# A change to a kernel

A Trainium2 kernel in raw Bass. Each change is traced through the code before it is run; then its result is given, and at the end why.

## The inputs

From the reference program:

~~~python
kernel_name = 'mk_xattn_ffn_d1_seqx_r4_57d4df'
~~~

The reference program's inputs, by name, type and shape:

~~~text
x: float32 [16, 112, 256]
ctx_1024: float32 [16, 375, 256]
mask_BxS2_ik0: int32 [16, 375]
L0_xattn_Wq: float32 [256, 256]
L0_xattn_bq: float32 [256]
L0_xattn_Wk: float32 [256, 256]
L0_xattn_bk: float32 [256]
L0_xattn_Wv: float32 [256, 256]
L0_xattn_bv: float32 [256]
L0_xattn_Wo: float32 [256, 256]
L0_xattn_bo: float32 [256]
L0_ffn_router_w: float32 [256, 8]
L0_ffn_w1: float32 [8, 256, 512]
L0_ffn_w2: float32 [8, 512, 256]
~~~

## The kernel

This version passes the check below. Parts that the changes do not touch are left out, as marked.

~~~python
from contextlib import ExitStack
import concourse.bass as bass
from concourse import mybir
F32 = mybir.dt.float32
F32R = mybir.dt.float32r
I32 = mybir.dt.int32
ALU = mybir.AluOpType
ACT = mybir.ActivationFunctionType
AX = mybir.AxisListType
P = 128
B, S, D = 16, 112, 256
C = 375
CP = C + 1
H, DK = 16, 16
E, F = 8, 512
KD = D // P
KF = F // P
KT = 3
CT = C // KT
PAIRS = H // 2
# ... lines 21 to 23 left out
GB = 4
NG = B // GB
SG = GB * S
# ... lines 27 to 36 left out
R_MASK, R_MAX, ROWS = 96, 98, 100
A1 = 64
VM = A1 + 2 * DK + 1
VW = VM + 1
OW = 2 * DK + 1
# ... lines 42 to 45 left out
N_FILLS = 10
LOOPS = (B - 6) // 2
class Batch:
    def __init__(self, i, off):
        self.i, self.off = i, off
        self.par, self.turn, self.n = off % 2, i + off // 2, 2 * i + off
    def after(self, k):
        return Batch(self.i, self.off + k)
def xattn_moe_kernel(nc, x_rows, x_tiles, ctx_t, mask, wq_t, wk_t, wv_t, wo_t, bq, bk, bv, bo,
                     router_w, w1, w2, out):
    ctx = ExitStack()
    with ctx:
        def sem(name):
            return ctx.enter_context(nc.semaphore(name))
# ... lines 60 to 74 left out
        rw_raw = sb("router_raw", [P, KD, E])
        rwh = sb("router_hi", [P, KD, E], F32R)
        rwl = sb("router_lo", [P, KD, E], F32R)
        bv_b = sb("bv_b", [P, D])
        bo_b = sb("bo_b", [P, D])
        bq_c = sb("bq_c", [P, KD])
        bk_c = sb("bk_c", [P, KD])
        mask_c = sb("mask_c", [2, 2])
        stats = sb("stats", [P, B, 6])
        moments = sb("moments", [P, B, 2])
        std = sb("std", [P, B])
        rstd = sb("rstd", [P, B])
        pos = sb("gate_pos", [P, NT, E])
        eps_c = sb("eps_c", [P, 1])
        w1_raw = sb("w1_raw", [P, KD, F])
        w2_raw = sb("w2_raw", [P, KF, D])
        wraw = [w1_raw[:, 0:2, 0:256], w1_raw[:, 0:2, 256:512], w2_raw[:, 0:2, :], w2_raw[:, 2:4, :]]
# ... lines 92 to 111 left out
        ks = [sb(f"k_stack{p}", [P, PAIRS, CP], F32R) for p in range(2)]
        qs = [sb(f"q_stack{p}", [P, PAIRS, 2 * S], F32R) for p in range(2)]
        vf = sb("v_f32", [CT, KT, D])
        vs = [sb(f"v_stack{p}", [CT, KT, PAIRS, VW], F32R) for p in range(2)]
        q_hl_at = cursor["at"]
        pf = [sb(f"probs_f32{p}", [CT, KT, 4 * S]) for p in range(2)]
        ph = [sb(f"probs_hi{p}", [CT, KT, 4 * S], F32R) for p in range(2)]
        pl = [sb(f"probs_lo{p}", [CT, KT, 4 * S], F32R) for p in range(2)]
        ot_at = cursor["at"]
        ot = [sb(f"out_t{n}", [VM, 4 * S]) for n in range(QUADS)]
        neg_max = sb("neg_max", [S, H])
        mx_h = sb("max_hi", [H, S], F32R)
        mx_l = sb("max_lo", [H, S], F32R)
        rsum = sb("rsum", [S, H])
        ah = sb("attn_rows", [S, D])
        al = sb("attn_rows_by_lo", [S, D])
        attn_end = cursor["at"]
        cursor["at"] = q_hl_at
        qh = [sb(f"q_hi{p}", [P, KD, SG], F32R) for p in range(2)]
        ql = [sb(f"q_lo{p}", [P, KD, SG], F32R) for p in range(2)]
        xr = sb("x_rows_sb", [S, B, D])
        assert cursor["at"] <= ot_at
        cursor["at"] = ot_at
        qf = sb("q_f32", [P, KD, SG])
        assert cursor["at"] <= ot_at + 2 * 4 * S * 4
        cursor["at"] = attn_start
        x2 = sb("x2", [P, NT, D])
        assert cursor["at"] <= attn_start + 6 * KD * CP * 4, "x2 lies where the context's parts were"
# ... lines 140 to 144 left out
        xn2 = sb("xn2", [P, NT, D])
# ... lines 146 to 152 left out
        assert cursor["top"] <= nc.sbuf_usable_end, (cursor, nc.sbuf_usable_end)
        ps = ctx.enter_context(nc.psum_tensor("ps", [P, 8, 512], F32))
        k_scratch = [nc.dram_tensor(f"k_scratch{p}", [KD, H // KD, PARTS, DK, CP], F32).ap() for p in range(2)]
        q_scratch = nc.dram_tensor("q_scratch", [KD, H // KD, PARTS, DK, T], F32).ap()
        aw_in = [sem(f"aw_in{n}") for n in range(4)]
        ctx_in = [sem(f"ctx_in{p}") for p in range(2)]
        k_written = [sem(f"k_written{p}") for p in range(2)]
# ... lines 160 to 167 stand in the diff
            "wh_ready", "wl_ready", "rw_ready"))
        ch_ready, cl_ready, keep_ready, mrow_ready = (sem(n) for n in (
            "ch_ready", "cl_ready", "keep_ready", "mrow_ready"))
        kproj_done, kf_ready, kh_ready, kl_ready = (sem(n) for n in (
            "kproj_done", "kf_ready", "kh_ready", "kl_ready"))
        vproj_done, vf_ready, vh_ready, vl_ready = (sem(n) for n in (
            "vproj_done", "vf_ready", "vh_ready", "vl_ready"))
        smax_done, max_read, maxt_done, mx_ready = (sem(n) for n in (
            "smax_done", "max_read", "maxt_done", "mx_ready"))
        st_done, pf_ready, ph_ready, pl_even, pl_odd, pv_done = (sem(n) for n in (
            "st_done", "pf_ready", "ph_ready", "pl_even", "pl_odd", "pv_done"))
        ot_ready, ott_done, rsum_ready, o_read, an_ready, at_done = (sem(n) for n in (
            "ot_ready", "ott_done", "rsum_ready", "o_read", "an_ready", "at_done"))
        th_ready, tl_ready = (sem(n) for n in (
            "th_ready", "tl_ready"))
        stats_ready, mom_ready, std_ready, rstd_ready, xn_ready = (sem(n) for n in (
            "stats_ready", "mom_ready", "std_ready", "rstd_ready", "xn_ready"))
        xt_done, xh_ready, xl_ready = (sem(n) for n in (
            "xt_done", "xh_ready", "xl_ready"))
        qproj_done, qf_ready, qh_ready, ql_ready = (sem(n) for n in (
            "qproj_done", "qf_ready", "qh_ready", "ql_ready"))
        xb_ready, oproj_done, resid_added, chain_step, xn2_ready = (sem(n) for n in (
            "xb_ready", "oproj_done", "resid_added", "chain_step", "xn2_ready"))
        ft_done, fh_ready, fl_ready, route_done = (sem(n) for n in (
            "ft_done", "fh_ready", "fl_ready", "route_done"))
        logits_read, shifted_ready, gate_exp = (sem(n) for n in (
            "logits_read", "shifted_ready", "gate_exp"))
        ew_ready, h_done, hf_ready, hh_ready, hl_ready = (sem(n) for n in (
            "ew_ready", "h_done", "hf_ready", "hh_ready", "hl_ready"))
        y_done, y_added, out_written = (sem(n) for n in (
            "y_done", "y_added", "out_written"))
        v_rows = vf[:, :, :].rearrange("p k (h a d) -> p (k h) a d", a=2, d=DK)
        def v_part(b, part):
            cols = vs[b.par][:, :, :, :].rearrange("p k h n -> p (k h) n")
            return cols[:, :, DK * part:DK * part + A1 + DK].rearrange(
                "p h (a d) -> p h a d", d=DK)[:, :, 0::A1 // DK, :]
        def group(t, g):
# ... lines 205 to 208 left out
        def has(b):
            return not isinstance(b.n, int) or 0 <= b.n < B
        @block.sync
        def _(sp):
            def load_ctx(b):
                if not early(b, 2):
                    sp.wait_ge(ch_ready, b.n - 1)
                    sp.wait_ge(cl_ready, b.n - 1)
                    sp.wait_ge(keep_ready, b.n - 1)
                for k in range(KD):
                    sp.dma_start(c_raw[b.par][:, k, 0:C], ctx_t[k, :, bass.ds(b.n, 1), :]
                                 .rearrange("p a n -> p (a n)")).then_inc(ctx_in[b.par], 16)
                sp.dma_start(m_raw[b.par][:, 0:C], mask[bass.ds(b.n, 1), :].to_broadcast([P, C]))\
                    .then_inc(ctx_in[b.par], 16)
            def write_keys(b):
                sp.wait_ge(kh_ready, b.n + 1)
                sp.wait_ge(kl_ready, b.n + 1)
                for c, src in enumerate((kh, kh, kl)):
                    for t in range(KD):
                        sp.dma_start(k_scratch[b.par][t, :, c, :, :], src[:, t, :].bitcast(F32))\
                            .then_inc(k_written[b.par], 16)
            def stack_half(b, f):
# ... lines 231 to 234 left out
                pairs = slice(f * PAIRS // 2, (f + 1) * PAIRS // 2)
                sp.dma_start(ks[b.par][0:R_MASK, pairs, :].bitcast(F32),
                             k_scratch[b.par][f].rearrange("(q a) c d n -> (a c d) q n", a=2))\
                    .then_inc(stacked[b.par][f], 16)
                for a in range(2):
                    sp.dma_start(qs[b.par][48 * a:48 * a + 48, pairs, S * a:S * a + S].bitcast(F32),
# ... lines 241 to 243 left out
                sp.dma_start(ks[b.par][R_MASK:R_MASK + 2, pairs, :].bitcast(F32),
                             m_row[b.par][:, :].bitcast(F32).rearrange("p (a n) -> p a n", a=1)
                             .to_broadcast([2, PAIRS // 2, CP])).then_inc(stacked[b.par][f], 16)
            def stack_max(b):
                sp.wait_ge(mx_ready, 2 * (b.n + 1))
                for r, src in ((0, mx_h), (1, mx_l)):
                    sp.dma_start(qs[b.par][R_MAX + r:R_MAX + r + 1, :, :].bitcast(F32)
                                 .rearrange("p q (a n) -> p (q a) n", a=2),
                                 src[:, :].bitcast(F32)).then_inc(mx_stacked[b.par], 16)
            def turn(b):
                if has(b.after(4)):
                    load_ctx(b.after(4))
                if has(b.after(2)):
                    write_keys(b.after(2))
                    stack_half(b.after(2), 0)
                if has(b.after(1)):
                    stack_max(b.after(1))
# ... lines 261 to 297 stand in the diff
                for off in (2, 3):
                    turn(Batch(i, off))
            sp.wait_ge(wh_ready, 4)
            sp.wait_ge(wl_ready, 4)
            sp.dma_start(w1_raw[:, :, :], w1[0].rearrange("k p n -> p k n")).then_inc(ew_in, 16)
            sp.dma_start(w2_raw[:, :, :], w2[0].rearrange("k p n -> p k n")).then_inc(ew_in, 16)
            for b in range(2 + 2 * LOOPS, B):
                turn(Batch(0, b))
            def load_expert(e):
                sp.wait_ge(ew_ready, 4 * e)
                sp.dma_start(w1_raw[:, :, :], w1[bass.ds(e, 1), :, :, :].rearrange("a k p n -> p (a k) n"))\
                    .then_inc(ew_in, 16)
                sp.dma_start(w2_raw[:, :, :], w2[bass.ds(e, 1), :, :, :].rearrange("a k p n -> p (a k) n"))\
                    .then_inc(ew_in, 16)
            sp.wait_ge(vproj_done, 2 * B)
            sp.dma_start(x2[:, :, :], x_tiles.rearrange("n p d -> p n d")).then_inc(x2_in, 16)
# ... lines 314 to 321 left out
        def _(pool):
# ... lines 323 to 325 left out
            last.then_inc(zeros_set, 1)
            pool.memset(eps_c[:, :], LN_EPS)
            pool.memset(ident[:, :], 0.0).then_inc(ident_set, 1)
            pool.wait_ge(ident_set, 1)
            pool.affine_select(out=ident[:, :], in_=ident[:, :], compare_op=ALU.not_equal, fill=1.0, base=0,
                               pattern=[[-1, P]], channel_multiplier=1).then_inc(ident_set, 1)
            pool.wait_ge(ident_set, 2)
            def ctx_low(b):
                pool.wait_ge(ch_ready, b.n + 1)
                pool.tensor_tensor(cl[b.par][:, :, :], c_raw[b.par][:, :, :], ch[b.par][:, :, :].bitcast(F32),
                                   ALU.subtract).then_inc(cl_ready, 1)
            def key_low(b):
                pool.wait_ge(kh_ready, b.n + 1)
                if not early(b, 1):
                    before = b.after(-1)
                    pool.wait_ge(k_written[before.par], 96 * (before.turn + 1))
                pool.tensor_tensor(kl[:, :, :], kf[:, :, :], kh[:, :, :].bitcast(F32), ALU.subtract)\
                    .then_inc(kl_ready, 1)
            def value_low(b):
                pool.wait_ge(vh_ready, b.n + 1)
                heads = [v_part(b, part) for part in range(2)]
                pool.tensor_tensor(heads[1], v_rows, heads[0].bitcast(F32), ALU.subtract).then_inc(vl_ready, 1)
            def probs_low(b, j):
                pool.wait_ge(ph_ready, QUADS * b.n + j + 1)
                pool.tensor_tensor(pl[j % 2][:, :, :], pf[j % 2][:, :, :], ph[j % 2][:, :, :].bitcast(F32),
                                   ALU.subtract).then_inc(pl_odd, 1)
# ... lines 352 to 379 stand in the diff
                if has(b.after(2)):
                    key_low(b.after(2))
                if has(b.after(3)):
                    ctx_low(b.after(3))
                if has(b):
                    probs_low(b, 1)
                if has(b.after(-1)):
                    add_parts(b.after(-1))
                if has(b.after(1)):
                    value_low(b.after(1))
            def split_high(e, par):
                pool.wait_ge(ew_in, 32 * (e + 1))
# ... lines 392 to 395 left out
            def split_low(e, par):
                pool.wait_ge(ew_ready, 4 * e + 2)
                pool.tensor_tensor(w1l[par][:, :, :], w1_raw[:, :, :], w1h[par][:, :, :].bitcast(F32),
                                   ALU.subtract).then_inc(ew_ready, 1)
                pool.tensor_tensor(w2l[par][:, :, :], w2_raw[:, :, :], w2h[par][:, :, :].bitcast(F32),
                                   ALU.subtract).then_inc(ew_ready, 1)
            turn(first)
            turn(first.after(1))
            with pool.Fori(0, LOOPS) as i:
                for off in (2, 3):
                    turn(Batch(i, off))
            turn(Batch(0, B - 4))
            turn(Batch(0, B - 3))
            pool.wait_ge(ql_ready, NG)
            pool.wait_ge(qproj_done, 2 * NG)
            split_high(0, 0)
            turn(Batch(0, B - 2))
            split_low(0, 0)
# ... lines 414 to 420 stand in the diff
                                   bo_b[:, :].rearrange("p (a n) -> p a n", a=1).to_broadcast([P, 2, D]),
                                   ALU.add).then_inc(xb_ready, 1)
            pool.wait_ge(tl_ready, B)
            for e in range(1, E):
                split_high(e, e % 2)
                split_low(e, e % 2)
        @block.scalar
        def _(act):
            def attn_weight(n):
                act.wait_ge(aw_in[n], 16)
                act.copy(wh[:, n, :, :], wraw[n]).then_inc(wh_ready, 1)
            def ctx_high(b):
                act.wait_ge(ctx_in[b.par], 48 * (b.turn + 1))
                if early(b, 2):
                    act.wait_ge(zeros_set, 1)
                else:
                    act.wait_ge(vproj_done, 2 * (b.n - 1))
                act.copy(ch[b.par][:, :, :], c_raw[b.par][:, :, :]).then_inc(ch_ready, 1)
            def key_high(b):
                act.wait_ge(kf_ready, 2 * (b.n + 1))
                if not early(b, 1):
                    before = b.after(-1)
                    act.wait_ge(k_written[before.par], 96 * (before.turn + 1))
                act.copy(kh[:, :, :], kf[:, :, :]).then_inc(kh_ready, 1)
            def value_high(b):
                act.wait_ge(vf_ready, 2 * (b.n + 1))
                if not early(b, 2):
                    act.wait_ge(pv_done, QUADS * (b.n - 1))
                act.copy(v_part(b, 0), v_rows).then_inc(vh_ready, 1)
# ... lines 450 to 453 left out
            def exps(b, j):
# ... lines 455 to 458 left out
                src = ps[0:CT, BK_ST:BK_ST + KT, 0:4 * S]
                act.activation(pf[j % 2][:, :, :], src, ACT.Exp).then_inc(pf_ready, 1)
                if again:
                    act.wait_ge(pv_done, QUADS * b.n + j - 1)
                act.activation(ph[j % 2][:, :, :], src, ACT.Exp).then_inc(ph_ready, 1)
            def out_copy(b, j):
                act.wait_ge(pv_done, QUADS * b.n + j + 1)
# ... lines 466 to 482 stand in the diff
                    act.wait_ge(qproj_done, 2 * (g - 1))
                act.copy(xh[g % 2][:, :, :], ps[:, 0:2, 0:SG]).then_inc(xh_ready, 1)
            def q_high(g):
                act.wait_ge(qf_ready, 2 * (g + 1))
# ... lines 487 to 502 stand in the diff
                if has(b):
                    exps(b, 0)
                if has(b.after(-1)):
                    out_copy(b.after(-1), 2)
                if has(b.after(2)):
                    key_high(b.after(2))
# ... lines 509 to 512 left out
                if has(b.after(3)):
                    ctx_high(b.after(3))
# ... lines 515 to 517 left out
                if has(b.after(1)):
                    value_high(b.after(1))
# ... lines 520 to 526 left out
            with act.Fori(0, LOOPS) as i:
                for off in (2, 3):
                    turn(Batch(i, off))
            for b in range(2 + 2 * LOOPS, B + 1):
                turn(Batch(0, b))
            def flat_high(g):
                act.wait_ge(ft_done, g + 1)
                act.copy(group(fh, g), ps[:, BK_T + g % 2, :].rearrange("p (k n) -> p k n", k=KD))\
# ... lines 535 to 555 left out
        def _(dve):
            def attn_weight_low(n):
                dve.wait_ge(wh_ready, n + 1)
                dve.tensor_tensor(wl[:, n, :, :], wraw[n], wh[:, n, :, :].bitcast(F32), ALU.subtract)\
                    .then_inc(wl_ready, 1)
            def masks(b):
                dve.wait_ge(ctx_in[b.par], 48 * (b.turn + 1))
                if early(b, 2):
                    dve.wait_ge(zeros_set, 1)
                else:
                    dve.wait_ge(stacked[b.par][1], 64 * b.turn)
                dve.tensor_scalar(keep[b.par][:, :], m_raw[b.par][:, :], 0.0, None, ALU.not_equal)\
                    .then_inc(keep_ready, 1)
                dve.wait_ge(keep_ready, b.n + 1)
                dve.tensor_scalar(m_row[b.par][:, :], keep[b.par][0:2, :], mask_c[:, 0:1], mask_c[:, 1:2],
                                  ALU.mult, ALU.add).then_inc(mrow_ready, 1)
            def keys(b):
                for t in range(KD):
                    dve.wait_ge(kproj_done, 2 * b.n + t + 1)
                    if t == 0 and not early(b, 1):
                        dve.wait_ge(kl_ready, b.n)
                    dve.scalar_tensor_tensor(out=kf[:, t, :], in0=ps[:, BK_KV + t, 0:CP], scalar=bk_c[:, t:t + 1],
                                             in1=keep[b.par][:, :], op0=ALU.add, op1=ALU.mult)\
                        .then_inc(kf_ready, 1)
            def values(b):
                if not early(b, 1):
                    dve.wait_ge(vl_ready, b.n)
                dve.wait_ge(vproj_done, 2 * b.n + 1)
                dve.tensor_tensor(vf[:, 0:2, :], ps[0:CT, BK_KV, :].rearrange("p (k n) -> p k n", k=2),
                                  bv_b[0:CT, :].rearrange("p (a n) -> p a n", a=1).to_broadcast([CT, 2, D]),
                                  ALU.add).then_inc(vf_ready, 1)
                dve.wait_ge(vproj_done, 2 * b.n + 2)
                dve.tensor_tensor(vf[:, 2, :], ps[0:CT, BK_KV + 1, 0:D], bv_b[0:CT, :], ALU.add)\
                    .then_inc(vf_ready, 1)
            def attn_low(b):
                dve.wait_ge(th_ready, b.n + 1)
                col = bass.ds(S * b.n, S)
                dve.tensor_tensor(tl[:, :, col], ps[:, BK_AT, 0:KD * S].rearrange("p (k n) -> p k n", k=KD),
                                  th[:, :, col].bitcast(F32), ALU.subtract).then_inc(tl_ready, 1)
            def max_rows(b):
                dve.wait_ge(maxt_done, b.n + 1)
                if not early(b, 1):
                    before = b.after(-1)
                    dve.wait_ge(mx_stacked[before.par], 32 * (before.turn + 1))
                dve.tensor_copy(mx_h[:, :], ps[0:H, BK_MAX, 0:S]).then_inc(mx_ready, 1)
                dve.wait_ge(mx_ready, 2 * b.n + 1)
                dve.tensor_tensor(mx_l[:, :], ps[0:H, BK_MAX, 0:S], mx_h[:, :].bitcast(F32), ALU.subtract)\
                    .then_inc(mx_ready, 1)
            def maxima(b, heads):
                for h in heads:
                    dve.wait_ge(smax_done, H * b.n + h + 1)
                    if h == 0 and not early(b, 1):
                        dve.wait_ge(maxt_done, b.n)
                    dve.tensor_reduce(neg_max[:, h:h + 1], ps[0:S, BK_MAX + h % 2, 0:CP], AX.X, ALU.max,
                                      negate=True).then_inc(max_read, 1)
            def probs_low(b, j):
                dve.wait_ge(ph_ready, QUADS * b.n + j + 1)
                dve.tensor_tensor(pl[j % 2][:, :, :], pf[j % 2][:, :, :], ph[j % 2][:, :, :].bitcast(F32),
                                  ALU.subtract).then_inc(pl_even, 1)
            def normalise(b):
                dve.wait_ge(ott_done, b.n + 1)
                o = ps[0:S, BK_KV:BK_KV + 2, 0:8 * OW].rearrange("p k (h d) -> p k h d", h=8)
                r = rsum[:, :].rearrange("p (k h) -> p k h", k=2)
                dve.reciprocal(r, o[:, :, :, 2 * DK]).then_inc(rsum_ready, 1)
# ... lines 620 to 622 left out
                wide = rsum[:, :].rearrange("p (k h a) -> p k h a", k=2, a=1).to_broadcast([S, 2, 8, DK])
                for part, dst in ((0, ah), (1, al)):
                    dve.tensor_tensor(dst[:, :].rearrange("p (h k d) -> p k h d", k=2, h=8),
                                      o[:, :, :, DK * part:DK * (part + 1)], wide, ALU.mult).then_inc(o_read, 1)
            first = Batch(0, 0)
            dve.memset(mask_c[:, 0:1], -NEG_LO)
            dve.memset(mask_c[:, 1:2], NEG_LO).then_inc(const_set, 1)
            dve.wait_ge(const_set, 1)
            dve.memset(mask_c[0:1, 0:1], -NEG_HI)
            for e in range(E):
# ... lines 633 to 656 stand in the diff
            def x_low(g):
                dve.wait_ge(xh_ready, g + 1)
                dve.tensor_tensor(xl[g % 2][:, :, :], ps[:, 0:2, 0:SG], xh[g % 2][:, :, :].bitcast(F32),
                                  ALU.subtract).then_inc(xl_ready, 1)
            def queries(g):
                for t in range(KD):
                    dve.wait_ge(qproj_done, 2 * g + t + 1)
                    if g and t == 0:
# ... lines 665 to 691 stand in the diff
                    maxima(after, range(0, 4))
                    values(after)
                    maxima(after, range(4, 10))
                if has(b):
                    probs_low(b, 0)
                if has(after):
                    maxima(after, range(10, 12))
                if has(b.after(3)):
                    masks(b.after(3))
                if has(before):
                    normalise(before)
                if has(after):
                    maxima(after, range(12, H))
                    max_rows(after)
                if has(b):
                    probs_low(b, 2)
                if has(b.after(3)):
                    keys(b.after(3))
# ... lines 710 to 713 left out
            with dve.Fori(0, LOOPS) as i:
                for off in (2, 3):
                    turn(Batch(i, off))
            for b in range(2 + 2 * LOOPS, B + 1):
                turn(Batch(0, b))
# ... lines 719 to 730 left out
            def row_stats(g):
                dve.wait_ge(resid_added, g + 1)
                for n in (2 * g, 2 * g + 1):
                    last = dve.bn_stats(st2[:, n, :], x2[:, n, :])
# ... lines 735 to 757 left out
            def flat_low(g):
                dve.wait_ge(fh_ready, g + 1)
                dve.tensor_tensor(group(fl, g), ps[:, BK_T + g % 2, :].rearrange("p (k n) -> p k n", k=KD),
                                  group(fh, g).bitcast(F32), ALU.subtract).then_inc(fl_ready, 1)
# ... lines 762 to 795 left out
            def h_low(s, par):
                dve.wait_ge(hh_ready, s + 1)
                dve.tensor_tensor(hl[par][:, :, :], hf[par][:, :, :], hh[par][:, :, :].bitcast(F32),
                                  ALU.subtract).then_inc(hl_ready, 1)
# ... lines 800 to 835 left out
        def _(pe):
            def product(o, terms):
                for n, (lhs, rhs) in enumerate(terms):
                    last = pe.matmul(o, lhs, rhs, start=n == 0, stop=n == len(terms) - 1)
                return last
            def project_keys(b):
                pe.wait_ge(ch_ready, b.n + 1)
                pe.wait_ge(cl_ready, b.n + 1)
                if early(b, 4):
                    if b.n:
                        pe.wait_ge(*{1: (vf_ready, 2), 2: (kf_ready, 4), 3: (vf_ready, 4)}[b.n])
                else:
                    pe.wait_ge(o_read, 2 * (b.n - 3))
                for t in range(KD):
                    m = slice(t * P, (t + 1) * P)
                    product(ps[:, BK_KV + t, 0:CP],
                            [(w[:, 0, k, m], c[b.par][:, k, :]) for k in range(KD)
                             for w, c in ((wh, ch), (wl, ch), (wh, cl))]).then_inc(kproj_done, 1)
            def project_values(b, k3):
                if k3 == 0:
                    if early(b, 1):
                        pe.wait_ge(kf_ready, 2)
                    elif has(b.after(1)):
                        pe.wait_ge(kf_ready, 2 * (b.n + 2))
                    else:
# ... lines 861 to 867 stand in the diff
            def head_scores(b, heads):
                for h in heads:
                    if h % HALF == 0:
                        pe.wait_ge(stacked[b.par][h // HALF], 64 * (b.turn + 1))
                    if h >= 2:
                        pe.wait_ge(max_read, H * b.n + h - 1)
                    elif h == 0 and not early(b, 1):
                        pe.wait_ge(mx_ready, 2 * b.n)
                    elif h == 1 and not early(b, 3):
                        pe.wait_ge(tl_ready, b.n - 2)
                    pe.matmul(ps[0:S, BK_MAX + h % 2, 0:CP],
                              qs[b.par][0:R_MAX, h // 2, S * (h % 2):S * (h % 2) + S],
                              ks[b.par][0:R_MAX, h // 2, :], start=True, stop=True).then_inc(smax_done, 1)
            def max_transpose(b):
                pe.wait_ge(max_read, H * (b.n + 1))
                pe.transpose(ps[0:H, BK_MAX, 0:S], neg_max[:, :], ident[0:S, 0:S]).then_inc(maxt_done, 1)
            def quad_scores(b, j):
# ... lines 885 to 888 left out
                for k3 in range(KT):
                    for q in range(2):
                        last = pe.matmul(ps[0:CT, BK_ST + k3, 2 * S * q:2 * S * (q + 1)],
                                         ks[b.par][0:ROWS, 2 * j + q, k3 * CT:(k3 + 1) * CT],
                                         qs[b.par][0:ROWS, 2 * j + q, :], start=True, stop=True)
                last.then_inc(st_done, 1)
            def quad_outputs(b, j):
                pe.wait_ge((pl_even, pl_odd)[j % 2], 2 * b.n + j // 2 + 1)
                if j == 0:
                    pe.wait_ge(vl_ready, b.n + 1)
                if not (early(b, 1) and j < 1):
                    pe.wait_ge(ot_ready, QUADS * b.n + j)
                for q in range(2):
                    cols = slice(2 * S * q, 2 * S * (q + 1))
                    last = product(ps[0:VM, BK_OUT, cols],
                                   [(vs[b.par][:, k3, 2 * j + q, 0:VM], part[j % 2][:, k3, cols])
                                    for k3 in range(KT) for part in (ph, pl)])
# ... lines 906 to 925 left out
            def turn(b):
# ... lines 927 to 931 left out
                if has(after):
                    head_scores(after, range(0, 2))
                    project_values(after, 0)
                    head_scores(after, range(2, 3))
                    project_values(after, 1)
                    head_scores(after, range(3, 4))
                    project_values(after, 2)
                    head_scores(after, range(4, 5))
# ... lines 940 to 943 left out
                if has(after):
                    head_scores(after, range(5, 10))
                if has(b):
                    quad_scores(b, 2)
                if has(after):
                    head_scores(after, range(10, 12))
# ... lines 950 to 953 left out
                if has(after):
                    head_scores(after, range(12, H))
                if has(b):
                    quad_scores(b, 3)
                if has(after):
                    max_transpose(after)
                if has(b):
                    quad_outputs(b, 1)
                if has(b.after(3)):
                    project_keys(b.after(3))
# ... lines 964 to 975 stand in the diff
                    pe.wait_ge(ident_set, 2)
                else:
                    pe.wait_ge(xl_ready, g)
                for k in range(KD):
                    for b in range(GB):
                        last = pe.transpose(ps[:, k, S * b:S * (b + 1)], xr[:, GB * g + b, k * P:(k + 1) * P],
# ... lines 982 to 1005 stand in the diff
                for off in (2, 3):
                    turn(Batch(i, off))
            for b in range(2 + 2 * LOOPS, B + 1):
                turn(Batch(0, b))
            def project_output(g):
                for a in range(2):
                    m = slice((2 * g + a) * P, (2 * g + a + 1) * P)
                    last = product(ps[:, g, D * a:D * (a + 1)],
# ... lines 1014 to 1025 left out
            def route(g):
                pe.wait_ge(fl_ready, g + 1)
                for n in (2 * g, 2 * g + 1):
                    m = slice(n * P, (n + 1) * P)
# ... lines 1030 to 1034 left out
            def hidden(s, g, par, wpar, e):
# ... lines 1036 to 1039 left out
                m = slice(g * TG, (g + 1) * TG)
                for f in range(KF):
                    c = slice(f * P, (f + 1) * P)
# ... lines 1043 to 1058 left out
            pe.wait_ge(wl_ready, 4)
            pe.wait_ge(th_ready, B)
            pe.wait_ge(tl_ready, B)
# ... lines 1062 to 1114 left out
~~~

## The check

Each version is built for the chip and then run in the instruction-level simulator with its race detector on. The run must end, and the outputs must be finite and agree with the reference within bounds. A version can fail by a data race, a semaphore race, a deadlock, NaN or inf, wrong values, a read of memory that it has not written, or a refusal by the build. The simulator fills memory that was never written with NaN and refuses most reads of bytes that still belong to an earlier tile.

## Change 1, to the kernel above

~~~diff
--- before.py
+++ after.py
@@ -160,8 +160,8 @@
         stacked = [[sem(f"stacked{p}_{f}") for f in range(2)] for p in range(2)]
         mx_stacked = [sem(f"mx_stacked{p}") for p in range(2)]
         q_written = [sem(f"q_written{p}") for p in range(2)]
-        bias_in, xr_in, x2_in, rw_in, ew_in = (sem(n) for n in (
-            "bias_in", "xr_in", "x2_in", "rw_in", "ew_in"))
+        bias_in, vo_bias_in, xr_first_in, xr_rest_in, x2_in, rw_in, ew_in = (sem(n) for n in (
+            "bias_in", "vo_bias_in", "xr_first_in", "xr_rest_in", "x2_in", "rw_in", "ew_in"))
         zeros_set, const_set, ident_set, filled = (sem(n) for n in (
             "zeros_set", "const_set", "ident_set", "filled"))
         wh_ready, wl_ready, rw_ready = (sem(n) for n in (
@@ -261,37 +261,50 @@
                 if has(b.after(2)):
                     stack_half(b.after(2), 1)
             first = Batch(0, 0)
-            sp.dma_start(wraw[0], wk_t.rearrange("k p n -> p k n")).then_inc(aw_in[0], 16)
-            sp.wait_ge(zeros_set, 1)
-            load_ctx(first)
-            sp.dma_start(xr[:, :, :], x_rows.rearrange("b s d -> s b d")).then_inc(xr_in, 16)
-            sp.dma_start(wraw[1], wv_t.rearrange("k p n -> p k n")).then_inc(aw_in[1], 16)
-            sp.dma_start(bk_c[:, :], bk).then_inc(bias_in, 16)
-            sp.dma_start(bv_b[:, :], bv.to_broadcast([P, D])).then_inc(bias_in, 16)
-            sp.dma_start(bq_c[:, :], bq).then_inc(bias_in, 16)
-            load_ctx(first.after(1))
-            sp.dma_start(wraw[2], wq_t.rearrange("k p n -> p k n")).then_inc(aw_in[2], 16)
-            sp.dma_start(wraw[3], wo_t.rearrange("k p n -> p k n")).then_inc(aw_in[3], 16)
-            sp.dma_start(bo_b[:, :], bo.to_broadcast([P, D])).then_inc(bias_in, 16)
-            sp.dma_start(rw_raw[:, :, :], router_w.rearrange("k p n -> p k n")).then_inc(rw_in, 16)
-            write_keys(first)
-            load_ctx(first.after(2))
-            write_keys(first.after(1))
-            load_ctx(first.after(3))
-            for g in range(NG):
+            def load_rows(group, done):
+                sp.dma_start(xr[:, group, :], x_rows[group].rearrange("b s d -> s b d")).then_inc(done, 16)
+            def load_weight(n, w):
+                sp.dma_start(wraw[n], w.rearrange("k p n -> p k n")).then_inc(aw_in[n], 16)
+            def write_queries(g):
                 sp.wait_ge(qh_ready, g + 1)
                 sp.wait_ge(ql_ready, g + 1)
                 for c, src in enumerate((qh, ql, qh)):
                     for t in range(KD):
                         sp.dma_start(q_scratch[t, :, c, :, SG * g:SG * g + SG],
                                      src[g % 2][:, t, :].bitcast(F32)).then_inc(q_written[g % 2], 16)
+            second = first.after(1)
+            load_weight(0, wk_t)
+            sp.wait_ge(zeros_set, 1)
+            load_ctx(first)
+            load_rows(slice(0, GB), xr_first_in)
+            sp.dma_start(bk_c[:, :], bk).then_inc(bias_in, 16)
+            sp.dma_start(bq_c[:, :], bq).then_inc(bias_in, 16)
+            load_weight(1, wq_t)
+            load_rows(slice(GB, B), xr_rest_in)
+            load_weight(2, wv_t)
+            sp.dma_start(bv_b[:, :], bv.to_broadcast([P, D])).then_inc(vo_bias_in, 16)
+            load_ctx(second)
+            load_weight(3, wo_t)
+            sp.dma_start(bo_b[:, :], bo.to_broadcast([P, D])).then_inc(vo_bias_in, 16)
+            sp.dma_start(rw_raw[:, :, :], router_w.rearrange("k p n -> p k n")).then_inc(rw_in, 16)
+            write_keys(first)
+            write_queries(0)
+            sp.wait_ge(q_written[0], 96)
+            sp.wait_ge(filled, 3)
+            for f in range(2):
+                stack_half(first, f)
+            load_ctx(first.after(2))
+            write_keys(second)
+            write_queries(1)
+            load_ctx(first.after(3))
             sp.wait_ge(filled, N_FILLS)
+            for f in range(2):
+                stack_half(second, f)
+            write_queries(2)
+            stack_max(first)
+            write_queries(3)
             for p in range(2):
                 sp.wait_ge(q_written[p], 96 * NG // 2)
-            for b in (first, first.after(1)):
-                for f in range(2):
-                    stack_half(b, f)
-            stack_max(first)
             turn(first)
             turn(first.after(1))
             with sp.Fori(0, LOOPS) as i:
@@ -352,28 +365,41 @@
             def add_parts(b):
                 pool.wait_ge(o_read, 2 * (b.n + 1))
                 pool.tensor_tensor(ah[:, :], ah[:, :], al[:, :], ALU.add).then_inc(an_ready, 1)
+            def query_low(g):
+                pool.wait_ge(qh_ready, g + 1)
+                if g >= 2:
+                    pool.wait_ge(q_written[g % 2], 96)
+                pool.tensor_tensor(ql[g % 2][:, :, :], qf[:, :, :], qh[g % 2][:, :, :].bitcast(F32), ALU.subtract)\
+                    .then_inc(ql_ready, 1)
+            fills = [(ks[0][R_MASK:ROWS, :, :], 1.0), (qs[0][0:R_MASK, :, :], 0.0), (qs[0][R_MASK:ROWS, :, :], 1.0),
+                     (vs[0][:, :, :, OW - 1::A1], 1.0), (vs[0][:, :, :, OW:A1], 0.0),
+                     (ks[1][R_MASK:ROWS, :, :], 1.0), (qs[1][0:R_MASK, :, :], 0.0), (qs[1][R_MASK:ROWS, :, :], 1.0),
+                     (vs[1][:, :, :, OW - 1::A1], 1.0), (vs[1][:, :, :, OW:A1], 0.0)]
+            assert len(fills) == N_FILLS
+            def fill(numbers):
+                for n in numbers:
+                    what, value = fills[n]
+                    pool.memset(what.bitcast(F32), value).then_inc(filled, 1)
+                    pool.wait_ge(filled, n + 1)
             first = Batch(0, 0)
+            second = first.after(1)
+            fill(range(0, 2))
             ctx_low(first)
             pool.wait_ge(cl_ready, 1)
-            fills = [(vs[p][:, :, :, OW - 1::A1], 1.0) for p in range(2)]
-            fills += [(vs[p][:, :, :, OW:A1], 0.0) for p in range(2)]
-            fills += [(ks[p][R_MASK:ROWS, :, :], 1.0) for p in range(2)]
-            fills += [(qs[p][0:R_MASK, :, :], 0.0) for p in range(2)]
-            fills += [(qs[p][R_MASK:ROWS, :, :], 1.0) for p in range(2)]
-            assert len(fills) == N_FILLS
-            for n, (what, value) in enumerate(fills):
-                if n == 2:
-                    ctx_low(first.after(1))
-                    pool.wait_ge(cl_ready, 2)
-                if n == 4:
-                    key_low(first)
-                    value_low(first)
-                    pool.wait_ge(kl_ready, 1)
-                    pool.wait_ge(vl_ready, 1)
-                pool.memset(what.bitcast(F32), value).then_inc(filled, 1)
-                pool.wait_ge(filled, n + 1)
-            key_low(first.after(1))
+            fill(range(2, 5))
+            key_low(first)
+            ctx_low(second)
+            query_low(0)
+            pool.wait_ge(ql_ready, 1)
+            fill(range(5, 8))
+            value_low(first)
+            pool.wait_ge(vl_ready, 1)
+            fill(range(8, N_FILLS))
+            key_low(second)
+            query_low(1)
+            query_low(2)
             ctx_low(first.after(2))
+            query_low(3)
             def turn(b):
                 if has(b.after(-1)):
                     probs_low(b.after(-1), 3)
@@ -414,7 +440,7 @@
             turn(Batch(0, B - 1))
             turn(Batch(0, B))
             pool.wait_ge(x2_in, 16)
-            pool.wait_ge(bias_in, 64)
+            pool.wait_ge(vo_bias_in, 32)
             for g in range(NTG):
                 pair = slice(2 * g, 2 * g + 2)
                 pool.tensor_tensor(x2[:, pair, :], x2[:, pair, :],
@@ -466,17 +492,13 @@
                 if j == 0 and not early(b, 1):
                     act.wait_ge(ott_done, b.n)
                 act.copy(ot[j][:, :], ps[0:VM, BK_OUT, 0:4 * S]).then_inc(ot_ready, 1)
-            attn_weight(0)
-            first = Batch(0, 0)
-            ctx_high(first)
-            attn_weight(1)
-            ctx_high(first.after(1))
-            attn_weight(2)
-            act.wait_ge(mom_ready, B)
-            act.wait_ge(ident_set, 1)
-            act.activation(std[0:S, :], moments[0:S, :, 1], ACT.Sqrt, bias=eps_c[0:S, :]).then_inc(std_ready, 1)
-            key_high(first)
-            value_high(first)
+            def x_std(g):
+                act.wait_ge(mom_ready, GB * (g + 1))
+                if g == 0:
+                    act.wait_ge(ident_set, 1)
+                cols = slice(GB * g, GB * (g + 1))
+                act.activation(std[0:S, cols], moments[0:S, cols, 1], ACT.Sqrt, bias=eps_c[0:S, :])\
+                    .then_inc(std_ready, 1)
             def x_high(g):
                 act.wait_ge(xt_done, g + 1)
                 if g >= 2:
@@ -487,16 +509,32 @@
                 if g >= 2:
                     act.wait_ge(q_written[g % 2], 96)
                 act.copy(qh[g % 2][:, :, :], qf[:, :, :]).then_inc(qh_ready, 1)
+            first = Batch(0, 0)
+            second = first.after(1)
+            attn_weight(0)
+            ctx_high(first)
+            x_std(0)
+            attn_weight(1)
             x_high(0)
-            key_high(first.after(1))
-            for g in range(NG):
-                if g + 1 < NG:
-                    x_high(g + 1)
-                q_high(g)
+            key_high(first)
+            x_std(1)
+            ctx_high(second)
+            attn_weight(2)
+            q_high(0)
+            x_high(1)
+            x_std(2)
+            value_high(first)
+            key_high(second)
+            q_high(1)
+            x_high(2)
+            x_std(3)
+            q_high(2)
+            x_high(3)
+            ctx_high(first.after(2))
+            q_high(3)
             attn_weight(3)
             act.wait_ge(rw_in, 16)
             act.copy(rwh[:, :, :], rw_raw[:, :, :]).then_inc(rw_ready, 1)
-            ctx_high(first.after(2))
             for p in range(2):
                 act.wait_ge(q_written[p], 96 * NG // 2)
             def turn(b):
@@ -633,24 +671,18 @@
                 dve.memset(pos[:, :, e:e + 1], float(E - e))
             dve.memset(mask_c[0:1, 1:2], NEG_HI).then_inc(const_set, 1)
             dve.wait_ge(const_set, 2)
-            attn_weight_low(0)
-            masks(first)
-            attn_weight_low(1)
-            dve.wait_ge(bias_in, 64)
-            dve.wait_ge(xr_in, 16)
-            for b in range(B):
-                dve.bn_stats(stats[0:S, b, :], xr[:, b, :]).then_inc(stats_ready, 1)
-            for b in range(B):
-                dve.wait_ge(stats_ready, b + 1)
-                dve.bn_aggr(moments[0:S, b, :], stats[0:S, b, :]).then_inc(mom_ready, 1)
-            keys(first)
-            values(first)
-            masks(first.after(1))
-            attn_weight_low(2)
-            dve.wait_ge(std_ready, 1)
-            dve.reciprocal(rstd[0:S, :], std[0:S, :]).then_inc(rstd_ready, 1)
-            dve.wait_ge(rstd_ready, 1)
+            def x_stats(g):
+                dve.wait_ge(xr_rest_in if g else xr_first_in, 16)
+                for b in range(GB * g, GB * (g + 1)):
+                    dve.bn_stats(stats[0:S, b, :], xr[:, b, :]).then_inc(stats_ready, 1)
+                for b in range(GB * g, GB * (g + 1)):
+                    dve.wait_ge(stats_ready, b + 1)
+                    dve.bn_aggr(moments[0:S, b, :], stats[0:S, b, :]).then_inc(mom_ready, 1)
             def normalise_x(g):
+                dve.wait_ge(std_ready, g + 1)
+                cols = slice(GB * g, GB * (g + 1))
+                dve.reciprocal(rstd[0:S, cols], std[0:S, cols]).then_inc(rstd_ready, 1)
+                dve.wait_ge(rstd_ready, g + 1)
                 for b in range(GB * g, GB * (g + 1)):
                     dve.tensor_scalar(xr[:, b, :], xr[:, b, :], moments[0:S, b, 0:1], rstd[0:S, b:b + 1],
                                       ALU.subtract, ALU.mult).then_inc(xn_ready, 1)
@@ -665,27 +697,42 @@
                         dve.wait_ge(ql_ready, g)
                     dve.tensor_scalar(qf[:, t, :], ps[:, (2, BK_OUT)[t], 0:SG], bq_c[:, t:t + 1], DK ** -0.5,
                                       ALU.add, ALU.mult).then_inc(qf_ready, 1)
-                dve.wait_ge(qh_ready, g + 1)
-                dve.tensor_tensor(ql[g % 2][:, :, :], qf[:, :, :], qh[g % 2][:, :, :].bitcast(F32), ALU.subtract)\
-                    .then_inc(ql_ready, 1)
+            second, third = first.after(1), first.after(2)
+            attn_weight_low(0)
+            x_stats(0)
+            masks(first)
             normalise_x(0)
+            dve.wait_ge(bias_in, 32)
+            keys(first)
+            attn_weight_low(1)
             x_low(0)
-            keys(first.after(1))
+            x_stats(1)
             normalise_x(1)
-            for g in range(NG):
-                if g + 1 < NG:
-                    x_low(g + 1)
-                if g + 2 < NG:
-                    normalise_x(g + 2)
-                queries(g)
+            queries(0)
+            attn_weight_low(2)
+            x_low(1)
+            dve.wait_ge(vo_bias_in, 32)
+            values(first)
+            x_stats(2)
+            normalise_x(2)
+            masks(second)
+            keys(second)
+            queries(1)
+            x_low(2)
+            maxima(first, range(0, 8))
+            x_stats(3)
+            normalise_x(3)
+            queries(2)
+            x_low(3)
+            maxima(first, range(8, H))
+            max_rows(first)
+            queries(3)
+            masks(third)
+            keys(third)
             attn_weight_low(3)
             dve.wait_ge(rw_ready, 1)
             dve.tensor_tensor(rwl[:, :, :], rw_raw[:, :, :], rwh[:, :, :].bitcast(F32), ALU.subtract)\
                 .then_inc(rw_ready, 1)
-            masks(first.after(2))
-            keys(first.after(2))
-            maxima(first, range(H))
-            max_rows(first)
             def turn(b):
                 after, before = b.after(1), b.after(-1)
                 if has(after):
@@ -861,7 +908,7 @@
                         pe.wait_ge(o_read, 2 * (b.n - 2))
                 m = slice(k3 * CT, (k3 + 1) * CT)
                 last = product(ps[0:CT, BK_KV + k3 // 2, D * (k3 % 2):D * (k3 % 2) + D],
-                               [(c[b.par][:, k, m], w[:, 1, k, :]) for k in range(KD)
+                               [(c[b.par][:, k, m], w[:, 2, k, :]) for k in range(KD)
                                 for w, c in ((wh, ch), (wh, cl), (wl, ch))])
                 if k3 != 0:
                     last.then_inc(vproj_done, 1)
@@ -964,12 +1011,6 @@
                 if has(before):
                     attn_transpose(before)
             first = Batch(0, 0)
-            pe.wait_ge(wl_ready, 1)
-            project_keys(first)
-            pe.wait_ge(wl_ready, 2)
-            for k3 in range(KT):
-                project_values(first, k3)
-            project_keys(first.after(1))
             def x_transpose(g):
                 pe.wait_ge(xn_ready, GB * (g + 1))
                 if g == 0:
@@ -982,24 +1023,36 @@
                                             ident[0:S, 0:S])
                 last.then_inc(xt_done, 1)
             def project_queries(g):
-                pe.wait_ge(wl_ready, 3)
+                pe.wait_ge(wl_ready, 2)
                 pe.wait_ge(xl_ready, g + 1)
                 for t in range(KD):
                     if g >= 1:
                         pe.wait_ge(qf_ready, 2 * g - 1 + t)
                     m = slice(t * P, (t + 1) * P)
                     product(ps[:, (2, BK_OUT)[t], 0:SG],
-                            [(w[:, 2, k, m], x[g % 2][:, k, :]) for k in range(KD)
+                            [(w[:, 1, k, m], x[g % 2][:, k, :]) for k in range(KD)
                              for w, x in ((wh, xh), (wl, xh), (wh, xl))]).then_inc(qproj_done, 1)
+            pe.wait_ge(wl_ready, 1)
+            project_keys(first)
             x_transpose(0)
-            for g in range(NG):
-                if g + 1 < NG:
-                    x_transpose(g + 1)
-                project_queries(g)
+            project_queries(0)
+            x_transpose(1)
+            pe.wait_ge(wl_ready, 3)
+            for k3 in range(KT):
+                project_values(first, k3)
+            project_keys(first.after(1))
+            project_queries(1)
+            x_transpose(2)
+            pe.wait_ge(filled, 3)
+            head_scores(first, range(0, 8))
+            project_queries(2)
+            x_transpose(3)
+            head_scores(first, range(8, H))
+            max_transpose(first)
+            project_queries(3)
             project_keys(first.after(2))
             pe.wait_ge(filled, N_FILLS)
-            head_scores(first, range(H))
-            max_transpose(first)
+            pe.wait_ge(qf_ready, KD * NG)
             turn(first)
             turn(first.after(1))
             with pe.Fori(0, LOOPS) as i:
~~~

### Trace

1. The diff, hunk by hunk.
   - Semaphores: `xr_in` goes; `vo_bias_in`, `xr_first_in`, `xr_rest_in` arrive.
   - Sync: weights reordered to k, q, v, o, `xr` loaded in two parts, biases on two semaphores. `write_queries` is a helper, and both early stackings and `stack_max(first)` move among the query writes.
   - Pool: `query_low` takes over `ql`; fills are reordered by parity; the late bias wait becomes `vo_bias_in` 32.
   - Scalar: `x_std(g)` by group and a new prologue order.
   - Vector: `x_stats(g)`, a reciprocal by group, `maxima(first)` split 0..7 and 8..15.
   - Tensor: values read weight slot 2 and queries slot 1. Its prologue is interleaved, with waits on `filled` 3 and `qf_ready` 8.

2. Do weight slots and data agree? `load_weight(1, wq_t)` fills `wraw[1]`, copied to `wh[:, 1]`, and queries read `w[:, 1, k, m]`. `load_weight(2, wv_t)` goes to slot 2, and values read `w[:, 2, k, :]`. Queries wait for `wl_ready` 2 and the value projection for 3. Slot 3 is still wo. Both are consistent.

3. Are the biases in place? `bias_in` gets 16 from `bk_c` and 16 from `bq_c`; Vector waits for 32 before `keys(first)`, which also covers `queries(0)`. `vo_bias_in` gets bv and bo, total 32, waited on before `values(first)` and by Pool before `bo_b`. Only full totals are awaited, as the Trainium skill's "DMA: Bandwidth & Descriptors" requires for DMAs sharing a semaphore.

4. Row data. The first load writes `xr[:, 0:4]` and the second `xr[:, 4:16]`. `x_stats(0)` waits for `xr_first_in` 16, later groups for `xr_rest_in` 16. `normalise_x(0)` writes only batches 0..3, so the pending load does not overlap. `x_std(g)` waits for `mom_ready` 4, 8, 12, 16. `std_ready` g+1 orders the reciprocal, and `rstd_ready` g+1 orders its use as a scalar. This matters because the skill's "VectorE: DVE Perf Modes" says the drain does not make such a read safe; the wait stands there.

5. Does any engine wait in a circle up to query group 0?
   - Vector: weight 0, stats 0, masks 0, then `std_ready` 1, which Scalar gives after `ctx_high(first)`.
   - Tensor: keys 0, then transposes 0 at `xn_ready` 4.
   - Scalar: `attn_weight(1)`, `x_high(0)` at `xt_done` 1, `key_high(first)` at `kf_ready` 2, `x_std(1)`.
   - Vector: `keys(first)` precedes `x_low(0)`, and `x_stats(1)` precedes the wait for `std_ready` 2.
   - Tensor then has `xl_ready` 1 and `wl_ready` 2 for `project_queries(0)`. No cycle appears.

6. The middle trip. After `queries(0)`, Scalar's `ctx_high(second)` and `attn_weight(2)` have already been reachable, so `wh_ready` 3 lets Vector reach `wl_ready` 3. `q_high(0)` gives `qh_ready` 1; Pool has passed `key_low(first)` and `ctx_low(second)`, so `ql_ready` becomes 1. Transposes 1 need `xn_ready` 8 and `xl_ready` 1. `values(first)` sees `vproj_done` 2, `x_stats(2)` gives `mom_ready` 12, and `value_high(first)` then releases Pool's `value_low(first)`. Keys 1 need `vf_ready` 2, `ch_ready` 2 and `cl_ready` 2, all produced earlier. `key_high(second)` needs `k_written[0]` 96, issued by Sync before any stacking.

7. Early stacking. `write_queries(0)` makes 3 x 2 DMAs, 96 on `q_written[0]`. Sync waits for 96 and `filled` 3. Is group 0 enough? It covers batches 0..3, hence both first and second. Fills 0, 1, 2 cover `ks[0]` rows 96:100, `qs[0]` rows 0:96 and `qs[0]` rows 96:100. The head scores read rows 0:98 only. A half adds one key, two query and one mask DMA, 64, matching the wait before heads 0 and 8. The first waits inside `stack_half` are left out.

8. Do `fills` collide with values? Value parts occupy columns 0..15 and 64..79, then 16..31 and 80..95. Fills write 32, 96 and 33..63. They are disjoint, and `filled` 10 precedes `turn(first)` on Tensor. Stacking the second batch on Sync also waits for 10.

9. Is `ql` safe on Pool? `query_low(g)` waits for `qh_ready` g+1, which follows `qf_ready` 2(g+1). `queries(g)` waits for `ql_ready` g before overwriting `qf`, and low g-1 itself followed high g-1. Buffer reuse at g=2 and 3 waits for `q_written[g % 2]` 96, and the second 96 cannot be issued until that very low part exists. The inputs are SBUF float32, legal on Pool.

10. The last trips. Heads 0..7 need stacked data and, from head 2 on, the `max_read` that Vector's own `maxima` gives, so Vector passes `maxima` and gives `mom_ready` 16; `x_std(3)` follows `x_high(2)`. `queries(2)` needs `ql_ready` 2, after `key_low(second)`. Heads 8..15 give `max_read` 16, the transpose gives `maxt_done` 1, and `max_rows` gives `mx_ready` 2 before `queries(3)`. Sync's `stack_max(first)` precedes `write_queries(3)` but depends on nothing from it. `q_high(3)` needs `q_written[1]` 96 from group 1. Pool's `ctx_low(first.after(2))` needs `ch_ready` 3, and Scalar does `ctx_high` before `q_high(3)`. It closes.

11. Batch 2 reuse: `load_ctx` waits for ready counts of 1; `masks(third)` waits for `stacked[0][1]` 64, and `stacked[0][0]` is implied by the scores already consumed. `keys(third)` has `kl_ready` 2, and the projection has `kf_ready` 4.

12. PSUM. Do the early scores share a bank with transposes (0, 1) or queries (2, `BK_OUT`)? The bank constants are left out. In the loop `BK_ST` takes three banks, `BK_MAX` two, `BK_OUT` one and `BK_KV` two, eight in all. The old code ran keys beside transposes, so KV is not 0..1, and no printed line puts MAX there. With ST at 0..2 all are disjoint. Before the first quad scores, `qf_ready` 8 shows banks 2 and `BK_OUT` read, and `x_low(3)` precedes `queries(3)` on Vector, so banks 0..1 are free too.

13. Overlays: `pf`, `ph`, `pl` lie over `qh`, `ql`, `xr`. Scalar still waits for both `q_written` at 192 before `turn`, which implies all transposes and lows. `qf` under `ot` is covered likewise.

14. No fault was found. The riskiest access is the early `head_scores(first, ...)`, closed by `filled` 3 and `stacked` 64, with bank numbers unprinted as the residual doubt. The forecast is a pass.

Verdict before the run: it passes the check (chance of passing: 83 in 100).

### Result

The version passed the check.

## Why change 1 passed

A near version failed with a data race:

~~~text
PsumBankConflict: PSUM bank conflict (core 0): PE WRITE(ps) and the earlier DVE READ(ps) both use PSUM bank 2, partitions 0-31, and nothing orders them: the earlier instruction is DVE instruction #106 and engine PE is only synchronized with DVE instructions through #105.
[cut]
~~~

From that version to this one:

~~~diff
--- before.py
+++ after.py
@@ -1053,4 +1053,5 @@
             project_keys(first.after(2))
             pe.wait_ge(filled, N_FILLS)
+            pe.wait_ge(qf_ready, KD * NG)
             turn(first)
             turn(first.after(1))
~~~

The easiest place to break is PSUM bank 2 at the handover from the prologue to `turn(first)`. `project_queries` writes `ps[:, (2, BK_OUT)[t], 0:SG]` and Vector reads it back in `queries(g)`. The `qf_ready` waits inside `project_queries(3)` are for 5 and 6, so they cover the reads only through group 2. The reads of group 3 stay open.

The old order closed them indirectly: head scores waited for `stacked`, and Sync stacked only after both `q_written` counts reached 192. Now both early batches are stacked before `write_queries(2)` and `stack_max(first)` precedes `write_queries(3)`, so those waits no longer imply that group 3 was read.

`pe.wait_ge(qf_ready, KD * NG)` asks for 2 * 4 = 8 increments, all the query reads in both banks. The near version lacks only this line. Its message names a PE write and DVE read #106 on bank 2, with PE synchronized only through #105. Likely the read is `queries(3)` at t = 0, just after `max_rows(first)`, and the write is the first quad scores into `BK_ST`, whose value is left out.

The rule, from the message and the Trainium skill's "PSUM — Partial Sum Buffer", is that two engines' accesses to one bank and quadrant must be ordered.

The trace in hindsight. The forecast was right. Step 12 decided it: "`qf_ready` 8 shows banks 2 and `BK_OUT` read" is the protection that the near version lacks. Step 12 assumed `BK_ST` at 0..2, since the bank constants are left out. The near message fits a PE write to bank 2 but does not name the instruction. Step 7 left the opening waits of `stack_half` open, as they are not printed. The pass settles, for the simulator, that the early head scores meet no bank conflict and that the interleaved prologue does not deadlock. The chip was not run.

To carry over. When early work is moved ahead of a wait on another engine that also covered the last reads of a PSUM bank, check that the next writer of that bank still waits for the last group's reads, since a per-group wait that trails by one group leaves those open.
